# A change to a kernel

A Trainium2 kernel in raw Bass. Each change is traced through the code before it is run; then its result is given, and at the end why.

## The inputs

From the reference program:

~~~python
kernel_name = 'mk_vit_tower_d2_tok_img1024_r4_36c0ed'
~~~

The reference program's inputs, by name, type and shape:

~~~text
x: float32 [64, 3, 84, 84]
L0_tok_pixel_masks: float32 [4, 1, 168, 168]
L0_tok_conv_w: float32 [256, 3, 14, 14]
L0_tok_class_emb: float32 [256]
L0_tok_la_ln_q_g: float32 [256]
L0_tok_la_ln_q_b: float32 [256]
L0_tok_la_wq: float32 [256, 256]
L0_tok_la_ln_kv_g: float32 [256]
L0_tok_la_ln_kv_b: float32 [256]
L0_tok_la_wkv: float32 [256, 512]
L0_tok_la_proj_w: float32 [256, 256]
L0_tok_la_proj_b: float32 [256]
L0_tok_ga_ln_q_g: float32 [256]
L0_tok_ga_ln_q_b: float32 [256]
L0_tok_ga_wq: float32 [256, 256]
L0_tok_ga_ln_kv_g: float32 [256]
L0_tok_ga_ln_kv_b: float32 [256]
L0_tok_ga_wkv: float32 [256, 512]
L0_tok_ga_proj_w: float32 [256, 256]
L0_tok_ga_proj_b: float32 [256]
L0_tok_mod_w: float32 [256, 256]
L0_tok_mod_b: float32 [256]
L0_attn_w_attn: float32 [768, 256]
L0_attn_w_proj: float32 [256, 256]
L0_ffn_router: float32 [256, 8]
L0_ffn_experts_gate: float32 [8, 256, 128]
L0_ffn_experts_up: float32 [8, 256, 128]
L0_ffn_experts_down: float32 [8, 128, 256]
L0_ffn_shared_gate: float32 [256, 256]
L0_ffn_shared_up: float32 [256, 256]
L0_ffn_shared_down: float32 [256, 256]
L1_attn_Wq: float32 [256, 256]
L1_attn_Wk: float32 [256, 256]
L1_attn_Wv: float32 [256, 256]
L1_attn_Wo: float32 [256, 256]
L1_ffn_w_gate: float32 [1024, 256]
L1_ffn_w_up: float32 [1024, 256]
L1_ffn_w_down: float32 [256, 1024]
~~~

## The kernel

This version passes the check below. Parts that the changes do not touch are left out, as marked.

~~~python
from contextlib import ExitStack
import numpy as np
import concourse.bass as bass
from concourse import mybir
F32 = mybir.dt.float32
BF16 = mybir.dt.bfloat16
ALU = mybir.AluOpType
ACT = mybir.ActivationFunctionType
AX = mybir.AxisListType
P = 128
C = 256
KC = C // P
NB = 64
T = 5
NTOK = NB * T
CONV_K = 3 * 14 * 14
CK = 5
CP = 120
NPATCH = 9
X_LOADS = [0, 1, 3, 6, 9, 12, 15, 18]
NT = 2 * NPATCH
LH, LD = 8, 32
HH = 8
HD = 16
E = 8
NM = E + 2
INNER = 1024
NI = INNER // P
EPS = 1e-5
MAGIC = 12582912.0
BLK = [0, 2, 1, 3, 4]
ROWS = [P, P, NB]
NEG = -3.0e38
C_ID, C_FOLD, C_IDX, C_COS, C_SIN, C_END = 0, 128, 192, 200, 264, 328
W_Q, W_KV, W_P, W_M, W_GQ, W_GKV, W_GP, W_END = 0, 256, 768, 1024, 1280, 1536, 2048, 2304
R_LAP, R_GAP, R_MOD, R_CLS = range(4)
G_LQ, G_LKV, G_GQ, G_GKV = 0, 2, 4, 6
# ... lines 38 to 62 left out
LN_ORDER = ([("tile", i) for i in range(9)] + [("q", 0)] + [("tile", i) for i in range(9, 14)] + [("cls", 0)]
            + [("tile", i) for i in range(14, 18)] + [("q", 1), ("lo", 0), ("at0", 0), ("lo", 1), ("at0", 1)]
            + [("moe", 0), ("moe", 1), ("at0", 2), ("moe", 2)] + [(n, j) for n in ("at1", "ffn") for j in range(3)])
LN = {k: i for i, k in enumerate(LN_ORDER)}
NLN = len(LN_ORDER)
TRUNK_NORMS = ("at0", "moe", "at1", "ffn")
XN = {k: i for i, k in enumerate(k for k in LN_ORDER if k[0] in TRUNK_NORMS)}
POOL_INTS = 1
NAB = 2 * P
MOE_ORDER = [8, 9] + list(range(E))
FIRST_QKV = (0, 2, 1, 3, 4)
XT_BANK = {"at0": (0, 0, 0), "moe": (0, 1, 2), "at1": (0, 1, 3)}
QKV_BANK = [(3, 7, 2, 6, 2), (6, 7, 0, 1, 2)]
YT_BANK = [(0, 1, 2), (4, 5, 4)]
AO_BANK = [(7, 6, 2), (6, 7, 5)]
def vit_tower(nc, xk, cw, cst, sel_in, fcols, frows, tokw, at0w, at0p, router, moe_gu, moe_d,
              at1w, at1p, ffg, ffu, ffd, out):
    with ExitStack() as ctx:
        def sb(name, shape, dt=F32):
            return ctx.enter_context(nc.sbuf_tensor(name, shape, dt))
        def sem(name):
            return ctx.enter_context(nc.semaphore(name))
        def bc(ap, axis, n):
            shape = list(ap.shape)
            shape.insert(axis, n)
            return ap.unsqueeze(axis).broadcast_to(shape)
        bank = [ctx.enter_context(nc.psum_tensor(f"bank{i}", [P, 512], F32)) for i in range(8)]
# ... lines 90 to 112 left out
        kvb = sb("kvb", [P, 6 + NPATCH, C])
        hm = sb("hm", [P, 2, INNER])
        act_m = sb("act_m", [P, 2, NAB + P])
        hqT = sb("hqT", [P, NI, P], BF16)
# ... lines 117 to 127 left out
        G = sb("G", [P, KC, LH])
# ... lines 129 to 144 left out
                names = "abcd"[:len(shape)]
                dims = dict(zip(names[1:], shape[1:]))
                got.append(part.rearrange(f"p ({' '.join(names)}) -> p {' '.join(names)}", **dims))
                at += n
            assert at <= whole.shape[1]
            return got
        ffw_sb, at1w_sb, at1p_sb, dn_sb = views(
            x_sb[:, :, :].rearrange("p c n -> p (c n)"), (3, 2 * INNER), (KC, 2, 3 * P), (KC, C), (NM, C))
        qkv, aprod, y, yT = views(kvb[:, :, :].rearrange("p i n -> p (i n)"), (T, 3 * P), (T, P), (T, P), (KC, NTOK))
        th, act_a = views(lnT[:, :, :, :].rearrange("p i c n -> p (i c n)"), (2, 512), (2, 512))
        ffq_sb, xn, xT = views(pe[:, :, :].rearrange("p i n -> p (i n)"), (3, 2 * INNER, BF16), (3, C), (KC, NTOK))
        xqT, rot = views(prod[:, :, :].rearrange("p t n -> p (t n)"), (KC, NTOK, BF16), (2, 2 * HH, HD))
        gateq = ffq_sb[:, 0, :].rearrange("p (c n) -> p c n", c=KC)
        upq = ffq_sb[:, 1, :].rearrange("p (c n) -> p c n", c=KC)
        downq = ffq_sb[:, 2, :].rearrange("p (c n) -> p c n", c=NI)
        h = sb("h", [P, 3, C])
        S = sb("S", [P, T, HH, T])
        S1 = sb("S1", [P, T, HH])
        lg = sb("lg", [P, 3, E])
        rt = sb("rt", [P, 5, 3, E])
        rs = sb("rs", [P, 3, 3])
        c3 = sb("c3", [P, 2, 3, E], BF16)
        c3T = sb("c3T", [3 * E, NAB], BF16)
        cc = sb("cc", [P, E // 2])
        junk = sb("junk", [P, 2 * INNER], BF16)
        wsum = sb("wsum", [P, 5])
        wsc = sb("wsc", [P, 5])
        winv = sb("winv", [P, 5])
        wf = sb("wf", [P, 2])
        fx = sb("fx", [P, 8, 3])
        hmx = sb("hmx", [P, 3])
        stats = sb("stats", [P, NLN, 6])
        mv = sb("mv", [P, NLN, 2])
        veps = sb("veps", [P, NLN])
        rstd = sb("rstd", [P, NLN])
        nhalf = sb("nhalf", [P, 1])
        magic = sb("magic", [P, 2])
        ld_cst, ld_sel, ld_fc, ld_fr = (sem(n) for n in ("ld_cst", "ld_sel", "ld_fc", "ld_fr"))
        ld_x = [sem(f"ld_x{i}") for i in range(7)]
        ld_cw = [sem(f"ld_cw{i}") for i in range(2)]
        ld_tq, ld_tkv, ld_tp, ld_tg = (sem(n) for n in ("ld_tq", "ld_tkv", "ld_tp", "ld_tg"))
        ld_at0, ld_rt, ld_at1 = sem("ld_at0"), sem("ld_rt"), sem("ld_at1")
        ld_gu = [sem(f"ld_gu{i}") for i in range(3)]
        ld_dn = sem("ld_dn")
        ld_ff = sem("ld_ff")
        chain = sem("chain")
        pchain = sem("pchain")
        var_ready, rstd_ready = sem("var_ready"), sem("rstd_ready")
        consts_ready = sem("consts_ready")
        xh_ready = sem("xh_ready")
        norm_ready = sem("norm_ready")
        red_added = sem("red_added")
        pe_step = {k: sem("pe_" + k) for k in
                   ("conv", "T", "kv", "K", "V", "clsT", "gq", "qT", "q", "aggT", "proj", "loT", "mod",
                    "lnloT", "gv", "gs", "pT", "fold", "cls", "sumA")}
        ev = {k: sem("ev_" + k) for k in
              ("conv", "T", "kv", "clsT", "gq", "qT", "q", "aggT", "proj", "loT", "mod", "lnloT",
               "gs", "pgv", "pT", "fold", "cls", "sumA")}
        local_exp, local_arg = sem("local_exp"), sem("local_arg")
        scored = sem("scored")
        agg_ready = sem("agg_ready")
        g_ready = sem("g_ready")
        gexp, garg = sem("gexp"), sem("garg")
        gp_ready = sem("gp_ready")
        abs_done = sem("abs_done")
        intA = sem("intA")
        scaledB, intB = sem("scaledB"), sem("intB")
        xn_ready = sem("xn_ready")
        xnT_done, xT_ready = sem("xnT_done"), sem("xT_ready")
        qkv_done, qkv_ready = sem("qkv_done"), sem("qkv_ready")
        at_arg, at_exp = sem("at_arg"), sem("at_exp")
        rot_ready, rot_used = sem("rot_ready"), sem("rot_used")
        probs_ready = sem("probs_ready")
        y_ready, yT_done, yT_ready, ao_done = sem("y_ready"), sem("yT_done"), sem("yT_ready"), sem("ao_done")
        h_ready = sem("h_ready")
        rt_done, rt_arg, rt_exp, c3_ready, c3T_done, c3T_ready = (
            sem(n) for n in ("rt_done", "rt_arg", "rt_exp", "c3_ready", "c3T_done", "c3T_ready"))
        coef_done = sem("coef_done")
        acc_done = sem("acc_done")
        gu_done, th_ready, gu_used, act_ready, dn_done = (
            sem(n) for n in ("gu_done", "th_ready", "gu_used", "act_ready", "dn_done"))
        cgu_done, cth_ready, chid_ready, chT_done, cact_ready, cdn_done, cc_ready = (
            sem(n) for n in ("cgu_done", "cth_ready", "chid_ready", "chT_done", "cact_ready", "cdn_done", "cc_ready"))
        scB_ready = sem("scB_ready")
        xq_ready, xqT_done, xqT_ready = sem("xq_ready"), sem("xqT_done"), sem("xqT_ready")
        hs_ready = sem("hs_ready")
        fg_done, fth_ready, fg_used = sem("fg_done"), sem("fth_ready"), sem("fg_used")
        hq_ready, hqT_done, hqT_ready, fd_done = sem("hq_ready"), sem("hqT_done"), sem("hqT_ready"), sem("fd_done")
        tscale_ready = sem("tscale_ready")
        stored = sem("stored")
        STEPS = tokenizer_steps()
        block = ctx.enter_context(nc.Block())
        @block.sync
        def _(sp):
            xmain = xk.rearrange("(c p) n -> p c n", p=CP)
            cmain = cw.rearrange("(c p) n -> p c n", p=CP)
            def load_x(g):
                cols = slice(X_LOADS[g] * P, X_LOADS[g + 1] * P)
                sp.dma_start(x_sb[0:CP, :, cols], xmain[:, :, cols]).then_inc(ld_x[g], 16)
            load_x(0)
            sp.dma_start(cw_sb[:, 0:2, :], cmain[:, 0:2, :]).then_inc(ld_cw[0], 16)
            sp.dma_start(cw_sb[:, 2:CK, :], cmain[:, 2:CK, :]).then_inc(ld_cw[1], 16)
            load_x(1)
            load_x(2)
            sp.dma_start(fc[:, :, :], fcols).then_inc(ld_fc, 16)
            sp.dma_start(cst_sb[:, :], cst).then_inc(ld_cst, 16)
            load_x(3)
            sp.dma_start(tw[:, :, W_Q:W_KV], tokw[:, :, W_Q:W_KV]).then_inc(ld_tq, 16)
            sp.dma_start(tw[:, :, W_KV:W_P], tokw[:, :, W_KV:W_P]).then_inc(ld_tkv, 16)
            load_x(4)
            sp.dma_start(at0w_sb[:, :, :, :], at0w).then_inc(ld_at0, 16)
            sp.dma_start(at0p_sb[:, :, :], at0p).then_inc(ld_at0, 16)
            load_x(5)
            sp.dma_start(fr[:, :, :], bc(frows, 0, P)).then_inc(ld_fr, 16)
            load_x(6)
            sp.dma_start(tw[:, :, W_GQ:W_END], tokw[:, :, W_GQ:W_END]).then_inc(ld_tg, 16)
            sp.dma_start(tw[:, :, W_P:W_GQ], tokw[:, :, W_P:W_GQ]).then_inc(ld_tp, 16)
            sp.dma_start(router_sb[:, :, :], router).then_inc(ld_rt, 16)
            sp.dma_start(sel[:, :, :], sel_in).then_inc(ld_sel, 16)
            sp.dma_start(gu_sb[:, 8:10], moe_gu[:, 8:10]).then_inc(ld_gu[0], 16)
            sp.dma_start(gu_sb[:, 0:4], moe_gu[:, 0:4]).then_inc(ld_gu[1], 16)
            sp.dma_start(gu_sb[:, 4:8], moe_gu[:, 4:8]).then_inc(ld_gu[2], 16)
            sp.wait_ge(pe_step["conv"], NT)
            sp.dma_start(dn_sb[:, :, :], moe_d).then_inc(ld_dn, 16)
            for i, w in enumerate((ffg, ffu, ffd)):
                sp.dma_start(ffw_sb[:, i, :], w).then_inc(ld_ff, 16)
            sp.dma_start(at1w_sb[:, :, :, :], at1w).then_inc(ld_at1, 16)
            sp.dma_start(at1p_sb[:, :, :], at1p).then_inc(ld_at1, 16)
            for s in (0, 2, 1, 3, 4):
                j, half = BLK[s] // 2, BLK[s] % 2
                sp.wait_ge(h_ready, 9 + j + 1)
                sp.dma_start(out[:, s, :], h[half * NB:(half + 1) * NB, j, :]).then_inc(stored, 16)
            sp.wait_ge(stored, 16 * T)
        @block.tensor
        def _(te):
            def mm(o, l, r, c, n):
                return te.matmul(o, l, r, start=(c == 0), stop=(c == n - 1))
            def keep_warm(b, n):
                for _ in range(n):
                    te.matmul(bank[b][:, 0:P], ones[:, :], ones[:, :], start=True, stop=True)
            def turn(o, src, np_):
                for c in range(KC):
                    last = te.transpose(o[:, c, 0:np_], src[0:np_, c * P:(c + 1) * P], ident[0:np_, 0:np_])
                return last
            def chunks(b, n=P):
                return bank[b][:, 0:KC * P].rearrange("p (c n) -> p c n", c=KC)
            def conv(i):
                if i in X_LOADS:
                    te.wait_ge(ld_x[X_LOADS.index(i)], 16)
                if i >= 2:
                    te.wait_ge(ev["conv"], i - 1)
                cols = slice(i * P, (i + 1) * P)
                for c in range(CK):
                    if i == 0 and c in (0, 2):
                        te.wait_ge(ld_cw[c // 2], 16)
                    last = mm(bank[i % 2][:, 0:C], x_sb[0:CP, c, cols], cw_sb[:, c, :], c, CK)
                last.then_inc(pe_step["conv"], 1)
            def tile_T(i):
                te.wait_ge(norm_ready, i + 1)
                if i >= 2:
                    te.wait_ge(ev["T"], i - 1)
                if i == 0:
                    te.wait_ge(ld_cst, 16)
                turn(chunks(2 + i % 2), pe[:, i, :], P).then_inc(pe_step["T"], 1)
            def key_value(u, i, c0, c1):
                if u == 0:
                    te.wait_ge(ld_tkv, 16)
                te.wait_ge(ev["T"], i + 1)
                if u >= 2:
                    te.wait_ge(ev["kv"], u - 1)
                for c in range(KC):
                    last = mm(bank[4 + u % 2][:, 0:c1 - c0], lnT[:, i % NPATCH, c, :], tw[:, c, W_KV + c0:W_KV + c1], c, KC)
                return last
            def tile_kv(i):
                key_value(i, i, 0, 2 * C).then_inc(pe_step["kv"], 1)
            def tile_k(i):
                key_value(i, i, 0, C).then_inc(pe_step["K"], 1)
            def tile_v(i):
                key_value(i + NPATCH, i, C, 2 * C).then_inc(pe_step["V"], 1)
            def cls_T(_):
                te.wait_ge(ld_cst, 16)
                te.wait_ge(xh_ready, 2)
                te.wait_ge(ev["qT"], 1)
                turn(chunks(6), xh[:, 2, :], P).then_inc(pe_step["clsT"], 1)
# ... lines 329 to 335 left out
            def q_T(w):
                te.wait_ge(xh_ready, 1 + 2 * w)
                if w:
                    te.wait_ge(ev["aggT"], 1)
                turn(chunks(6), xh[:, w, :], P).then_inc(pe_step["qT"], 1)
# ... lines 341 to 348 left out
            def sum_a(_):
                te.wait_ge(abs_done, 2)
                te.wait_ge(consts_ready, 5)
                mm(bank[7][:, 0:2], ones[:, :], wsum[:, 0:2], 0, 1).then_inc(pe_step["sumA"], 1)
            def agg_T(w):
                te.wait_ge(agg_ready, w + 1)
                te.wait_ge(ev["lnloT"] if w else ev["clsT"], 1)
                turn(chunks(6), agg[:, :], P).then_inc(pe_step["aggT"], 1)
# ... lines 357 to 364 left out
            def lo_T(w):
                te.wait_ge(ev["proj"], w + 1)
                te.wait_ge(ev["aggT"] if w else ev["qT"], 2)
                turn(chunks(6), lo[:, w, :], P).then_inc(pe_step["loT"], 1)
            def mod(w):
                te.wait_ge(ev["loT"], w + 1)
                te.wait_ge(ev["proj"] if w else ev["q"], 2)
                for c in range(KC):
                    last = mm(bank[7][:, 0:C], loT[:, c, :], tw[:, c, W_M:W_GQ], c, KC)
                last.then_inc(pe_step["mod"], 1)
            def lnlo_T(w):
                te.wait_ge(xh_ready, 4 + w)
                te.wait_ge(ev["loT"], w + 1)
                turn(chunks(6), xh[:, w, :], P).then_inc(pe_step["lnloT"], 1)
# ... lines 379 to 399 left out
            def fold_halves(_):
                te.wait_ge(ev["pgv"], 1)
                for c in range(KC):
                    for w in range(2):
                        last = mm(bank[5][:, c * NB:(c + 1) * NB], pgv[:, w, c * P:(c + 1) * P], fold, w, 2)
                last.then_inc(pe_step["fold"], 1)
            def cls_out(_):
                te.wait_ge(ev["fold"], 1)
                for c in range(KC):
                    last = mm(bank[5][0:NB, C:2 * C], gfold[:, c, :], tw[:, c, W_GP:W_END], c, KC)
                last.then_inc(pe_step["cls"], 1)
            def tokens_T(n, j):
                te.wait_ge(xn_ready, XN[n, j] + 1)
                turn(chunks(XT_BANK[n][j]), xn[:, j, :], ROWS[j]).then_inc(xnT_done, 1)
# ... lines 414 to 421 left out
            def first_T(j):
                if j == 0:
                    te.wait_ge(ev["conv"], NT)
                else:
                    te.wait_ge(xT_ready, 1 if j == 1 else XN["moe", 0] + 1)
                tokens_T("at0", j)
# ... lines 428 to 446 left out
            def project(layer, j, wp):
                te.wait_ge(yT_ready, 3 * layer + (2 if j < 2 else 3))
                for c in range(KC):
                    last = mm(bank[AO_BANK[layer][j]][0:ROWS[j], 0:C], yT[:, c, j * P:j * P + ROWS[j]],
                              wp[:, c, :], c, KC)
                last.then_inc(ao_done, 1)
# ... lines 453 to 479 left out
            def coef_T():
                te.wait_ge(c3_ready, 1)
                bankb = bank[3][0:3 * E, 0:P].bitcast(BF16)
                for j in range(2):
                    last = te.transpose(bankb[:, j * P:(j + 1) * P], c3[:, j, :, :].rearrange("p a e -> p (a e)"), identb[:, :])
                last.then_inc(c3T_done, 1)
# ... lines 486 to 533 left out
            def class_T(q):
                te.wait_ge(chid_ready, q + 1)
                te.transpose(bank[4 + q % 2][:, 2 * P:3 * P], act_a[:, q % 2, NAB:NAB + P], ident).then_inc(chT_done, 1)
# ... lines 537 to 544 left out
            tokens_T("moe", 1)
            gate_up(0)
            route_logits(0)
            first_T(2)
            gate_up(1)
            first_qkv(4)
            gate_up(2)
            down(0)
            gate_up(3)
            down(1)
            te.wait_ge(ld_sel, 16)
            te.wait_ge(consts_ready, 5)
            coef_T()
            coef_rows(2)
            for i in range(4, NM):
                gate_up(i)
                if i == 6:
                    project(0, 2, at0p_sb)
                if i == 8:
                    route_logits(1)
                coef_rows(i - 1)
                down(i - 2)
                if i == 5:
                    y_T(0, 2)
                if i == 7:
                    tokens_T("moe", 2)
            class_gate_up(0)
            coef_rows(NM - 1)
            down(NM - 2)
            class_gate_up(1)
            down(NM - 1)
            class_T(0)
            class_T(1)
            class_down(0)
            class_gate_up(2)
            class_down(1)
            class_gate_up(3)
            te.wait_ge(ld_at1, 32)
            te.wait_ge(h_ready, 4)
            tokens_T("at1", 0)
            class_T(2)
            te.wait_ge(h_ready, 5)
            tokens_T("at1", 1)
            class_T(3)
            token_qkv(1, 0, at1w_sb)
            token_qkv(1, 1, at1w_sb)
            class_down(2)
            class_gate_up(4)
            class_down(3)
            token_qkv(1, 2, at1w_sb)
            class_T(4)
            token_qkv(1, 3, at1w_sb)
            class_down(4)
            keep_warm(3, 18)
            te.wait_ge(at_arg, 3)
            keep_warm(3, 2)
            tokens_T("at1", 2)
            token_qkv(1, 4, at1w_sb)
            keep_warm(3, 3)
            y_T(1, 0)
            keep_warm(3, 4)
            y_T(1, 1)
            project(1, 0, at1p_sb)
            project(1, 1, at1p_sb)
            keep_warm(3, 6)
            te.wait_ge(h_ready, 8)
            keep_warm(3, 10)
            def grid_T(j):
                te.wait_ge(xq_ready, j + 1)
                if j == 2:
                    te.wait_ge(xqT_ready, 2)
                turn(chunks(min(6 + j, 7)), xn[:, j, :], ROWS[j]).then_inc(xqT_done, 1)
            def ff_up(k):
                j, half = k // 2, k % 2
                te.wait_ge(xqT_ready, j + 1)
                if k >= 2:
                    te.wait_ge(fg_used, k - 1)
                for gu, wq in enumerate((gateq, upq)):
                    for c in range(KC):
                        last = mm(bank[2 * gu + k % 2][0:ROWS[j], :], xqT[:, c, j * P:j * P + ROWS[j]],
                                  wq[:, c, half * 512:(half + 1) * 512], c, KC)
                last.then_inc(fg_done, 1)
            def ff_down(j):
                r = ROWS[j]
                for half in range(2):
                    te.wait_ge(hs_ready, 2 * j + half + 1)
                    if j == 0 and half:
                        te.wait_ge(h_ready, 9)
                    if j:
                        te.wait_ge(hqT_ready, 2 * j - 1 + half)
                    for c in range(NI // 2):
                        k = half * NI // 2 + c
                        last = te.transpose(bank[4 + half][:, c * P:c * P + r], hm[0:r, j % 2, k * P:(k + 1) * P],
                                            ident[0:r, 0:r])
                    last.then_inc(hqT_done, 1)
                if j == 1:
                    te.wait_ge(xqT_ready, 3)
                if j == 2:
                    te.wait_ge(h_ready, 10)
                for c in range(NI):
                    if c % (NI // 2) == 0:
                        te.wait_ge(hqT_ready, 2 * j + 1 + c // (NI // 2))
                    last = mm(bank[6 + j % 2][0:r, 0:C], hqT[:, c, 0:r], downq[:, c, :], c, NI)
                last.then_inc(fd_done, 1)
            te.wait_ge(intB, 6)
            grid_T(0)
            ff_up(0)
            ff_up(1)
            grid_T(1)
            y_T(1, 2)
            project(1, 2, at1p_sb)
            ff_up(2)
            ff_up(3)
            ff_down(0)
            grid_T(2)
            ff_up(4)
            ff_up(5)
            ff_down(1)
            ff_down(2)
        @block.scalar
        def _(ac):
            def copy(o, i):
                return ac.activation(o, i, ACT.Copy)
            def chunks(b):
                return bank[b][:, 0:KC * P].rearrange("p (c n) -> p c n", c=KC)
            def affine(o, b, g):
                for c in range(KC):
                    last = ac.activation(o(c), chunks(b)[:, c, :], ACT.Identity,
                                         bias=fc[:, g + 1, c:c + 1], scale=fc[:, g, c:c + 1])
                return last
            def conv(i):
                ac.wait_ge(pe_step["conv"], i + 1)
                copy(pe[:, i, :], bank[i % 2][:, 0:C]).then_inc(ev["conv"], 1)
            def tile_T(i):
                ac.wait_ge(pe_step["T"], i + 1)
                if i == 0:
                    ac.wait_ge(ld_fc, 16)
                if i >= NPATCH:
                    ac.wait_ge(pe_step["kv"], i - NPATCH + 1)
                affine(lambda c: lnT[:, i % NPATCH, c, :], 2 + i % 2, G_LKV).then_inc(ev["T"], 1)
            def tile_kv(i):
                ac.wait_ge(pe_step["kv"], i + 1)
                if i >= 6:
                    ac.wait_ge(scored, i // 3 - 1)
                k, v = i % 6, 6 + i
                copy(kvb[:, k:v + 1:v - k, :], bank[4 + i % 2][:, :].rearrange("p (a n) -> p a n", a=2)
                     ).then_inc(ev["kv"], 1)
            def tile_k(i):
                ac.wait_ge(pe_step["K"], i - NPATCH + 1)
                ac.wait_ge(scored, i // 3 - 1)
                copy(kvb[:, i % 6, :], bank[4 + i % 2][:, 0:C]).then_inc(ev["kv"], 1)
            def tile_v(i):
                ac.wait_ge(pe_step["V"], i - NPATCH + 1)
                ac.wait_ge(agg_ready, 1)
                copy(kvb[:, 6 + i - NPATCH, :], bank[4 + (i + NPATCH) % 2][:, 0:C]).then_inc(ev["kv"], 1)
            def cls_T(_):
                ac.wait_ge(pe_step["clsT"], 1)
                affine(lambda c: clsT[:, c, :], 6, G_GQ).then_inc(ev["clsT"], 1)
            def cls_q(_):
                ac.wait_ge(pe_step["gq"], 1)
                copy(gq[:, :], bank[7][:, 0:C]).then_inc(ev["gq"], 1)
            def q_T(w):
                if w == 0:
                    ac.wait_ge(ld_fc, 16)
                ac.wait_ge(pe_step["qT"], w + 1)
                if w:
                    ac.wait_ge(pe_step["q"], w)
                affine(lambda c: qlnT[:, c, :], 6, G_LQ).then_inc(ev["qT"], 1)
            def q_mm(w):
                ac.wait_ge(pe_step["q"], w + 1)
                ac.activation(q_sb[:, w, :], bank[7][:, 0:C], ACT.Copy, scale=float(C) ** -0.5).then_inc(ev["q"], 1)
            def exp_local(w):
                ac.wait_ge(local_arg, w + 1)
                ac.activation(sc[:, :, :], sc[:, :, :], ACT.Exp).then_inc(local_exp, 1)
            def agg_T(w):
                ac.wait_ge(pe_step["aggT"], w + 1)
                copy(aggT[:, :, :], chunks(6)).then_inc(ev["aggT"], 1)
            def lo_T(w):
                ac.wait_ge(pe_step["loT"], w + 1)
                copy(loT[:, :, :], chunks(6)).then_inc(ev["loT"], 1)
            def lnlo_T(w):
                ac.wait_ge(pe_step["lnloT"], w + 1)
                affine(lambda c: lnloT[:, c, w, :], 6, G_GKV).then_inc(ev["lnloT"], 1)
            def abs_sums(lots, first):
                for n, (i, src) in enumerate(lots):
                    if first + n:
                        ac.wait_ge(abs_done, first + n)
                    ac.activation(junk[:, 0:src.shape[1]], src, ACT.Abs, accum_out=wsum[:, i:i + 1]).then_inc(abs_done, 1)
            def abs_b(k):
                ac.wait_ge(ld_ff, 48)
                abs_sums([(2 + k, ffw_sb[:, k, :])], 2 + k)
            def abs_a(_):
                ac.wait_ge(ld_at0, 32)
                abs_sums([(0, at0w_flat), (1, at0p_flat)], 0)
            def exp_global(_):
                ac.wait_ge(garg, 1)
                ac.activation(gsc[:, :, :], gsc[:, :, :], ACT.Exp, scale=float(C) ** -0.5).then_inc(gexp, 1)
            def fold_halves(_):
                ac.wait_ge(pe_step["fold"], 1)
                copy(gfold[:, :, :], bank[5][:, 0:KC * NB].rearrange("p (c n) -> p c n", c=KC)).then_inc(ev["fold"], 1)
            def tokens_T(n, j):
                ac.wait_ge(xnT_done, XN[n, j] + 1)
                r = ROWS[j]
                copy(xT[:, :, j * P:j * P + r], chunks(XT_BANK[n][j])[:, :, 0:r]).then_inc(xT_ready, 1)
            def token_qkv(layer, n, s):
                ac.wait_ge(qkv_done, T * layer + n + 1)
                copy(qkv[:, s, :], bank[QKV_BANK[layer][s]][:, 0:3 * P]).then_inc(qkv_ready, 1)
            def exp_scores(layer, k):
                part = S[:, 0:4, :, :] if k == 0 else S[:, 4, :, :]
                ac.wait_ge(at_arg, 2 * layer + k + 1)
                ac.activation(part, part, ACT.Exp, scale=wf[:, 0:1] if layer == 0 else HD ** -0.5).then_inc(at_exp, 1)
# ... lines 756 to 775 left out
            def route_exp(part):
                t = ((0, 2), (2, 3))[part]
                ac.wait_ge(rt_arg, part + 1)
                ac.activation(lg[:, t[0]:t[1], :], lg[:, t[0]:t[1], :], ACT.Exp).then_inc(rt_exp, 1)
            def coef_T():
                ac.wait_ge(c3T_done, 1)
                copy(c3T[:, :], bank[3][0:3 * E, 0:P].bitcast(BF16)).then_inc(c3T_ready, 1)
            def gate_tanh(i):
                ac.wait_ge(gu_done, i + 1)
                if i >= 2:
                    ac.wait_ge(gu_used, i - 1)
                ac.activation(th[:, i % 2, 0:NAB], bank[4 + i % 2][:, 0:NAB], ACT.Tanh, scale=0.5).then_inc(th_ready, 1)
            def class_tanh(q):
                ac.wait_ge(cgu_done, q + 1)
                ac.activation(th[:, q % 2, NAB:NAB + P], bank[4 + q % 2][:, 0:P], ACT.Tanh, scale=0.5
                              ).then_inc(cth_ready, 1)
            def class_T(q):
                ac.wait_ge(chT_done, q + 1)
                if q >= 2:
                    ac.wait_ge(cdn_done, q - 1)
                copy(act_m[:, q % 2, NAB:NAB + P], bank[4 + q % 2][:, 2 * P:3 * P]).then_inc(cact_ready, 1)
# ... lines 797 to 799 left out
            gate_tanh(1)
            token_qkv(0, 4, 4)
            abs_b(2)
            gate_tanh(2)
            gate_tanh(3)
            coef_T()
            exp_scores(0, 1)
            for i in range(4, NM):
                gate_tanh(i)
                if i == 8:
                    route_exp(1)
                if i == 4:
                    ac.wait_ge(scB_ready, 1)
                k, part = (i - 4) // 2, slice((i % 2) * INNER, (i % 2 + 1) * INNER)
                ac.activation(ffw_sb[:, k, part], ffw_sb[:, k, part], ACT.Copy,
                              scale=winv[:, 2 + k:3 + k]).then_inc(scaledB, 1)
                if i == 5:
                    y_T(0, 2)
                if i == 7:
                    tokens_T("moe", 2)
            class_tanh(0)
            class_tanh(1)
            class_T(0)
            class_T(1)
            class_tanh(2)
            class_tanh(3)
            tokens_T("at1", 0)
            class_T(2)
            tokens_T("at1", 1)
            class_T(3)
            token_qkv(1, 0, 0)
            token_qkv(1, 1, 1)
            class_tanh(4)
            token_qkv(1, 2, 2)
            class_T(4)
            token_qkv(1, 3, 3)
            exp_scores(1, 0)
            tokens_T("at1", 2)
            token_qkv(1, 4, 4)
            y_T(1, 0)
            y_T(1, 1)
            exp_scores(1, 1)
            ac.activation(junk[:, 0:1], magic[:, 0:1], ACT.Silu).then_inc(abs_done, 1)
            def grid_T(j):
                ac.wait_ge(xqT_done, j + 1)
                ac.activation(xqT[:, :, j * P:j * P + ROWS[j]], chunks(min(6 + j, 7))[:, :, 0:ROWS[j]], ACT.Identity,
                              bias=magic[:, 1:2]).then_inc(xqT_ready, 1)
            def ff_tanh(k):
                j = k // 2
                ac.wait_ge(fg_done, k + 1)
                ac.wait_ge(tscale_ready, j + 1)
                if k >= 2:
                    ac.wait_ge(fg_used, k - 1)
                r = ROWS[j]
                ac.activation(th[0:r, k % 2, :], bank[k % 2][0:r, :], ACT.Silu,
                              scale=fx[0:r, 3, j:j + 1]).then_inc(fth_ready, 1)
            def ff_grid(j):
                r = ROWS[j]
                ac.wait_ge(hq_ready, j + 1)
                for half in range(2):
                    o = hm[0:r, j % 2, half * 512:(half + 1) * 512]
                    ac.activation(o, o, ACT.Identity, bias=magic[0:r, 0:1], scale=fx[0:r, 6, j:j + 1]).then_inc(hs_ready, 1)
            def ff_T(j):
                r = ROWS[j]
                for half in range(2):
                    ac.wait_ge(hqT_done, 2 * j + half + 1)
                    if j:
                        ac.wait_ge(fd_done, j)
                    ac.activation(hqT[:, half * NI // 2:(half + 1) * NI // 2, 0:r],
                                  bank[4 + half][:, :].rearrange("p (c n) -> p c n", c=NI // 2)[:, :, 0:r],
                                  ACT.Identity, bias=magic[:, 1:2]).then_inc(hqT_ready, 1)
            grid_T(0)
            ff_tanh(0)
            ff_tanh(1)
            grid_T(1)
            y_T(1, 2)
            ff_tanh(2)
            ff_grid(0)
            ff_tanh(3)
            ff_T(0)
            grid_T(2)
            ff_tanh(4)
            ff_tanh(5)
            ff_grid(1)
            ff_T(1)
            ff_grid(2)
            ff_T(2)
        @block.gpsimd
        def _(po):
            links = [0]
            def link(ins):
                links[0] += 1
                ins.then_inc(pchain, 1)
                po.wait_ge(pchain, links[0])
            po.memset(nhalf[:, :], -0.5).then_inc(consts_ready, 1)
            po.memset(ones[:, :], 1.0).then_inc(consts_ready, 1)
            po.memset(magic[:, 0:1], MAGIC).then_inc(consts_ready, 1)
            po.memset(magic[:, 1:2], -MAGIC).then_inc(consts_ready, 1)
            po.memset(S[:, :, :, :], NEG).then_inc(consts_ready, 1)
            po.wait_ge(consts_ready, 5)
            def root(key):
                r = ROWS[key[1]] if key[0] in ("at0", "moe", "at1", "ffn") else P
                i = LN[key]
                po.wait_ge(var_ready, i + 1)
                link(po.tensor_scalar(veps[0:r, i:i + 1], mv[0:r, i, 1:2], EPS, None, ALU.add))
                po.tensor_tensor(rstd[0:r, i:i + 1], veps[0:r, i:i + 1], nhalf[0:r, :], ALU.pow).then_inc(rstd_ready, 1)
            def add_patch(i):
                w, t = i // NPATCH, i % NPATCH
                if t == 0:
                    return
                po.wait_ge(ev["conv"], i + 1)
                if t > 1:
                    po.wait_ge(red_added, 8 * w + t - 1)
                po.tensor_tensor(red[:, w, :], pe[:, i, :], pe[:, i - 1, :] if t == 1 else red[:, w, :],
                                 ALU.add).then_inc(red_added, 1)
            def class_values(layer):
                po.wait_ge(probs_ready, layer + 1)
                v = qkv[:, :, 2 * P:3 * P].rearrange("p s (h d) -> p s h d", d=HD)
                pr = bc(S[:, T - 1, :, :].rearrange("p h s -> p s h"), 3, HD)
                link(po.tensor_tensor(aprod[:, :, :].rearrange("p s (h d) -> p s h d", d=HD), v, pr, ALU.mult))
                for s in range(1, T):
                    last = po.tensor_tensor(y[:, T - 1, :], aprod[:, 0, :] if s == 1 else y[:, T - 1, :], aprod[:, s, :],
                                            ALU.add)
                    if s < T - 1:
                        link(last)
                last.then_inc(y_ready, 1)
            for key in LN_ORDER:
                if key == ("at1", 0):
                    break
                if key == ("moe", 2):
                    class_values(0)
                if key[0] == "tile" and key[1] < NT - 2:
                    add_patch(key[1])
                if key in (("tile", NT - 3), ("tile", NT - 2)):
                    add_patch(key[1] + 1)
                root(key)
            for u in range(POOL_INTS):
                k, part = u // 2, slice((u % 2) * INNER, (u % 2 + 1) * INNER)
                po.wait_ge(scaledB, u + 1)
                w = ffw_sb[:, k, part]
                link(po.tensor_scalar(w, w, MAGIC, MAGIC + 1.0, ALU.add, ALU.min))
                po.tensor_scalar(ffq_sb[:, k, part], w, MAGIC - 1.0, MAGIC, ALU.max, ALU.subtract).then_inc(intB, 1)
            for j in range(2):
                root(("at1", j))
            def swap_halves(s):
                half = HD // 2
                v = qkv[:, s, 0:2 * P].rearrange("p (g d) -> p g d", d=HD)
                sin = cst_sb[:, C_SIN + HD * (s - 1):C_SIN + HD * s]
                if s > 2:
                    po.wait_ge(rot_used, s - 2)
                po.wait_ge(qkv_ready, T + s + 1)
                po.tensor_tensor(rot[:, s % 2, :, 0:half], v[:, :, half:HD], bc(sin[:, 0:half], 1, 2 * HH),
                                 ALU.mult).then_inc(rot_ready, 1)
                po.tensor_tensor(rot[:, s % 2, :, half:HD], v[:, :, 0:half], bc(sin[:, half:HD], 1, 2 * HH),
                                 ALU.mult).then_inc(rot_ready, 1)
            for s in range(1, T):
                if s == T - 1:
                    root(("at1", 2))
                swap_halves(s)
            for j in range(2):
                root(("ffn", j))
            class_values(1)
            root(("ffn", 2))
        @block.vector
        def _(ve):
            links = [0]
            def link(ins):
                links[0] += 1
                ins.then_inc(chain, 1)
                ve.wait_ge(chain, links[0])
            def chunks(b):
                return bank[b][:, 0:KC * P].rearrange("p (c n) -> p c n", c=KC)
            def ln_stats(key, src, r=P):
                i = LN[key]
                link(ve.bn_stats(stats[0:r, i, :], src))
                ve.bn_aggr(mv[0:r, i, :], stats[0:r, i, :]).then_inc(var_ready, 1)
            def ln_norm(key, dst, src, r=P):
                i = LN[key]
                ve.wait_ge(rstd_ready, i + 1)
                return ve.tensor_scalar(dst, src, mv[0:r, i, 0:1], rstd[0:r, i:i + 1], ALU.subtract, ALU.mult)
            def class_row():
                ve.wait_ge(ld_fr, 16)
                ln_stats(("cls", 0), fr[:, R_CLS, :])
                ve.tensor_tensor(clsb[:, :], fr[0:NB, R_CLS, :], fr[0:NB, R_GAP, :], ALU.add)
                ln_norm(("cls", 0), xh[:, 2, :], fr[:, R_CLS, :]).then_inc(xh_ready, 1)
            def stats_tile(i):
                ve.wait_ge(ev["conv"], i + 1)
                ln_stats(("tile", i), pe[:, i, :])
            def norm_tile(i):
                w, t = i // NPATCH, i % NPATCH
                ve.wait_ge(red_added, 8 * w + max(t, 1))
                ln_norm(("tile", i), pe[:, i, :], pe[:, i, :]).then_inc(norm_ready, 1)
            def query_stats(w):
                ve.wait_ge(red_added, 8 * w + 8)
                link(ve.tensor_scalar(red[:, w, :], red[:, w, :], 1.0 / NPATCH, None, ALU.mult))
                ln_stats(("q", w), red[:, w, :])
            def query_norm(w):
                ln_norm(("q", w), xh[:, w, :], red[:, w, :]).then_inc(xh_ready, 1)
            def class_query():
                ve.wait_ge(ev["gq"], 1)
                link(ve.tensor_tensor(gprod[:, :, :], tw[:, :, W_GKV:W_GKV + C], bc(gq[:, :], 1, KC), ALU.mult))
                ve.tensor_reduce(G[:, :, :], gprod[:, :, :].rearrange("p c (h d) -> p c h d", d=LD), AX.X,
                                 ALU.add).then_inc(g_ready, 1)
# ... lines 1003 to 1012 left out
            def window_softmax(w):
# ... lines 1014 to 1018 left out
                link(ve.tensor_reduce(z, by_head, AX.X, ALU.add))
                link(ve.reciprocal(z, z))
                link(ve.tensor_tensor(sc[:, :, :], sc[:, :, :], bc(z, 1, NPATCH), ALU.mult))
            def weigh(t0, t1):
                return ve.tensor_tensor(prod[:, t0:t1, :].rearrange("p t (h d) -> p t h d", d=LD),
                                        kvb[:, 6 + t0:6 + t1, :].rearrange("p t (h d) -> p t h d", d=LD),
                                        bc(sc[:, t0:t1, :], 3, LD), ALU.mult)
            def window_values_first():
                ve.tensor_reduce(agg[:, :], prod[:, 0:NPATCH, :].rearrange("p t f -> p f t"), AX.X, ALU.add
                                 ).then_inc(agg_ready, 1)
                ve.wait_ge(agg_ready, 1)
# ... lines 1030 to 1046 left out
            def local_norm(w):
                ve.wait_ge(pe_step["qT"], w + 1)
                ln_norm(("lo", w), xh[:, w, :], lo[:, w, :]).then_inc(xh_ready, 1)
            def trunk_rows(w):
                ve.wait_ge(pe_step["mod"], w + 1)
                ve.tensor_tensor(h[:, w, :], bank[7][:, 0:C], fr[:, R_MOD, :], ALU.add).then_inc(ev["mod"], 1)
                ve.wait_ge(ev["mod"], w + 1)
                ln_stats(("at0", w), h[:, w, :])
            def trunk_norm(w):
                if w == 0:
                    ve.wait_ge(pe_step["T"], NT)
                ln_norm(("at0", w), xn[:, w, :], h[:, w, :]).then_inc(xn_ready, 1)
            def scales_a():
# ... lines 1060 to 1063 left out
                link(last)
                link(ve.reciprocal(winv[:, 0:2], wsc[:, 0:2]))
                link(ve.tensor_scalar(wf[:, 0:1], wsc[:, 0:1], wsc[:, 0:1], HD ** -0.5, ALU.mult, ALU.mult))
                ve.tensor_tensor(wf[:, 1:2], wsc[:, 0:1], wsc[:, 1:2], ALU.mult).then_inc(ev["sumA"], 1)
            def clipped_integers(o, w, top):
                link(ve.tensor_scalar(w, w, MAGIC, MAGIC + top, ALU.add, ALU.min))
                return ve.tensor_scalar(o, w, MAGIC - top, MAGIC, ALU.max, ALU.subtract)
            def integers_a():
                for i, w in enumerate((at0w_flat, at0p_flat)):
                    link(ve.tensor_scalar(w, w, winv[:, i:i + 1], MAGIC, ALU.mult, ALU.add))
                    link(ve.tensor_scalar(w, w, MAGIC - 2.0, MAGIC + 2.0, ALU.max, ALU.min))
                    ve.tensor_scalar(w, w, MAGIC, None, ALU.subtract).then_inc(intA, 1)
            for i in range(NT):
                stats_tile(i)
# ... lines 1078 to 1129 left out
            def softmax_part(k):
                t0, t1 = ((0, 4), (4, 5))[k]
                return (S[:, t0:t1, :, :].rearrange("p t h s -> p (t h) s"),
                        S1[:, t0:t1, :].rearrange("p t h -> p (t h)"))
            def softmax_shift(k):
                rows, m = softmax_part(k)
                link(ve.tensor_reduce(m, rows, AX.X, ALU.max))
                ve.tensor_tensor(rows, rows, bc(m, 2, T), ALU.subtract).then_inc(at_arg, 1)
            def softmax_divide(layer, k):
                rows, m = softmax_part(k)
                ve.wait_ge(at_exp, 2 * layer + k + 1)
                link(ve.tensor_reduce(m, rows, AX.X, ALU.add))
                link(ve.reciprocal(m, m))
                return ve.tensor_tensor(rows, rows, bc(m, 2, T), ALU.mult)
            def values(layer, t):
# ... lines 1145 to 1174 left out
            for t in range(4):
                values(0, t)
            link(ve.reciprocal(gsm[:, 2, :], gsm[:, 1, :]))
            ve.tensor_tensor(gsc[:, :, :], gsc[:, :, :], bc(gsm[:, 2, :], 1, 4), ALU.mult).then_inc(gp_ready, 1)
            ve.wait_ge(pe_step["pT"], 1)
# ... lines 1180 to 1187 left out
            def expert_norm(j):
                r = ROWS[j]
                ve.wait_ge(xnT_done, XN["at0", j] + 1)
                ln_norm(("moe", j), xn[0:r, j, :], h[0:r, j, :], r).then_inc(xn_ready, 1)
            def route(part):
# ... lines 1193 to 1206 left out
                def probabilities():
                    ve.wait_ge(rt_exp, part + 1)
                    link(ve.tensor_reduce(z, lgp, AX.X, ALU.add))
                    link(ve.reciprocal(z, z))
                    link(ve.tensor_tensor(prob, lgp, bc(z, 2, E), ALU.mult))
                def choose(k):
# ... lines 1213 to 1239 left out
            def expert(i):
# ... lines 1241 to 1245 left out
                if i >= 2:
# ... lines 1247 to 1251 left out
                    if i == 2:
                        link(ve.tensor_scalar(wsc[:, 2:5], bank[3][:, 384:387], 1.0 / (C * INNER), 1e-5,
                                              ALU.mult, ALU.max))
                        ve.reciprocal(winv[:, 2:5], wsc[:, 2:5]).then_inc(scB_ready, 1)
                    ve.tensor_tensor(act_m[:, i % 2, 0:NAB], a, bank[3][:, 0:NAB], ALU.mult).then_inc(act_ready, 1)
                else:
# ... lines 1258 to 1266 left out
            def clear_scores():
                ve.wait_ge(y_ready, T)
                link(ve.memset(S[:, :, :, :], NEG))
            def integers_b(u):
                k, part = u // 2, slice((u % 2) * INNER, (u % 2 + 1) * INNER)
                ve.wait_ge(scaledB, u + 1)
                clipped_integers(ffq_sb[:, k, part], ffw_sb[:, k, part], 1.0).then_inc(intB, 1)
# ... lines 1274 to 1279 left out
            def attention_norm(j):
                r = ROWS[j]
                ln_norm(("at1", j), xn[0:r, j, :], h[0:r, j, :], r).then_inc(xn_ready, 1)
# ... lines 1283 to 1292 left out
            expert(1)
            probabilities()
            choose(0)
            choose(1)
            split()
            shift, probabilities, choose, halves = route(1)
            beside = {2: [lambda: softmax_divide(0, 1).then_inc(probs_ready, 1)],
                      5: [lambda: add_attention(0, 2)], 6: [lambda: expert_norm(2), clear_scores],
                      7: [shift], 8: [probabilities, lambda: choose(0)], 9: [lambda: choose(1), halves]}
            for i in range(2, NM):
                expert(i)
                for part in beside.get(i, []):
                    part()
            class_expert(0)
            ve.wait_ge(cc_ready, 1)
            class_expert(1)
            add_experts(0)
            add_experts(1)
            attention_norm(0)
            attention_norm(1)
            class_expert(2)
            class_expert(3)
            integers_b(1)
            integers_b(2)
            score(1, 1, 0)
            integers_b(3)
            score(1, 2, 1)
            class_expert(4)
            integers_b(4)
            integers_b(5)
            score(1, 3, 2)
            add_experts(2)
            score(1, 4, 3)
            softmax_shift(0)
            attention_norm(2)
            link(softmax_divide(1, 0))
            for t in range(4):
                values(1, t)
            score(1, 5, 4)
            softmax_shift(1)
            ve.memset(fx[:, 0, :], 1.0)
            add_attention(1, 0)
            add_attention(1, 1)
            softmax_divide(1, 1).then_inc(probs_ready, 1)
            amax, sx, unit, gscale, least, hsize, sh, fo = (fx[:, i] for i in range(8))
            def grid_tokens(j0, j1):
                cols = slice(j0, j1)
                for j in range(j0, j1):
                    r = ROWS[j]
                    ln_norm(("ffn", j), xn[0:r, j, :], h[0:r, j, :], r).then_inc(xn_ready, 1)
                for j in range(j0, j1):
                    r = ROWS[j]
                    ve.wait_ge(xn_ready, 9 + j + 1)
                    last = ve.tensor_reduce(amax[0:r, j:j + 1], xn[0:r, j, :], AX.X, ALU.max, apply_absolute_value=True)
                link(last)
                link(ve.tensor_scalar(amax[:, cols], amax[:, cols], 1.0 / 127.0, 1e-5 / 127.0, ALU.mult, ALU.max))
                link(ve.reciprocal(sx[:, cols], amax[:, cols]))
                for j in range(j0, j1):
                    r = ROWS[j]
                    ve.tensor_scalar(xn[0:r, j, :], xn[0:r, j, :], sx[0:r, j:j + 1], MAGIC, ALU.mult, ALU.add
                                     ).then_inc(xq_ready, 1)
                for j in range(j0, j1):
                    ve.tensor_scalar(gscale[:, j:j + 1], amax[:, j:j + 1], wsc[:, 2:3], None, ALU.mult
                                     ).then_inc(tscale_ready, 1)
                    last = ve.tensor_scalar(unit[:, j:j + 1], amax[:, j:j + 1], wsc[:, 3:4], None, ALU.mult)
                return last
            def least_sizes(j0, j1, units):
                cols = slice(j0, j1)
                link(units)
                link(ve.reciprocal(least[:, cols], unit[:, cols]))
                link(ve.tensor_scalar(least[:, cols], least[:, cols], 1e-5 / 127.0, None, ALU.mult))
            def ff_act(k):
                j, half = k // 2, k % 2
                r = ROWS[j]
                ve.wait_ge(fth_ready, k + 1)
                if j == 2:
                    ve.wait_ge(hqT_done, 2)
                o = hm[0:r, j % 2, half * 512:(half + 1) * 512]
                ve.tensor_tensor(o, th[0:r, k % 2, :], bank[2 + k % 2][0:r, :], ALU.mult).then_inc(fg_used, 1)
            def ff_scale(j):
                r = ROWS[j]
                col = slice(j, j + 1)
                ve.wait_ge(fg_used, 2 * j + 2)
                link(ve.tensor_reduce(hmx[0:r, col], hm[0:r, j % 2, :], AX.X, ALU.max, apply_absolute_value=True))
                link(ve.tensor_scalar(hsize[0:r, col], hmx[0:r, col], 1.0 / 127.0, least[0:r, col], ALU.mult, ALU.max))
                ve.reciprocal(sh[0:r, col], hsize[0:r, col]).then_inc(hq_ready, 1)
                link(ve.tensor_scalar(fo[0:r, col], hsize[0:r, col], unit[0:r, col], wsc[0:r, 4:5], ALU.mult, ALU.mult))
            def ff_out(j):
                r = ROWS[j]
                ve.wait_ge(fd_done, j + 1)
                ve.scalar_tensor_tensor(h[0:r, j, :], bank[6 + j % 2][0:r, 0:C], fo[0:r, j:j + 1], h[0:r, j, :],
                                        ALU.mult, ALU.add).then_inc(h_ready, 1)
            grid_tokens(0, 1)
            least_sizes(0, 2, grid_tokens(1, 2))
            ff_act(0)
            ff_act(1)
            ff_scale(0)
            add_attention(1, 2)
            ff_act(2)
            least_sizes(2, 3, grid_tokens(2, 3))
            ff_act(3)
            ff_scale(1)
            ff_act(4)
            ff_act(5)
            ff_scale(2)
            ff_out(0)
            ff_out(1)
            ff_out(2)
def kernel(**inputs):
    import ml_dtypes
    import concourse.bacc as _bacc
    from concourse.bass_utils import run_bass_kernel_spmd as _run
    a = {k: np.asarray(v) for k, v in inputs.items()}
    def rows(w):
        return w.reshape(w.shape[0] // P, P, w.shape[1]).transpose(1, 0, 2)
    xk = a["x"].reshape(NB, 3, 2, 3, 14, 2, 3, 14).transpose(1, 4, 7, 5, 3, 6, 2, 0).reshape(CONV_K, NT * P)
    cw = a["L0_tok_conv_w"].reshape(C, CONV_K).T
    xk, cw = (np.concatenate([m, np.zeros((CK * CP - CONV_K, m.shape[1]), m.dtype)]) for m in (xk, cw))
    t = lambda n: a["L0_tok_" + n]
    tokw = rows(np.concatenate([t("la_wq"), t("la_wkv"), t("la_proj_w"), t("mod_w"), t("ga_wq"), t("ga_wkv"),
                                t("ga_proj_w")], axis=1))
    fcols = np.stack([t(n) for n in ("la_ln_q_g", "la_ln_q_b", "la_ln_kv_g", "la_ln_kv_b", "ga_ln_q_g", "ga_ln_q_b",
                                     "ga_ln_kv_g", "ga_ln_kv_b")]).reshape(8, KC, P).transpose(2, 0, 1)
    frows = np.stack([t("la_proj_b"), t("ga_proj_b"), t("mod_b"), t("class_emb")])
    def halves(w):
        return rows(w.T.reshape(C, 3, 2, P).transpose(0, 2, 1, 3).reshape(C, 6 * P)).reshape(P, KC, 2, 3 * P)
    at1 = np.concatenate([a["L1_attn_Wq"], a["L1_attn_Wk"], a["L1_attn_Wv"]])
    eg, eu = (a["L0_ffn_experts_" + n].transpose(1, 0, 2) for n in ("gate", "up"))
    sg, su = (a["L0_ffn_shared_" + n].reshape(C, 2, P) for n in ("gate", "up"))
    gu = np.stack([np.concatenate([eg, sg], axis=1), np.concatenate([eu, su], axis=1)], axis=2)
    moe_gu = gu.reshape(KC, P, NM, 2, P).transpose(1, 2, 3, 0, 4)
    moe_d = np.concatenate([a["L0_ffn_experts_down"], a["L0_ffn_shared_down"].reshape(2, P, C)]).transpose(1, 0, 2)
    cst = np.zeros((P, C_END), np.float32)
    cst[:, C_ID:C_ID + P] = np.eye(P)
    cst[:, C_FOLD:C_FOLD + NB] = np.tile(np.eye(NB), (2, 1))
    cst[:, C_IDX:C_IDX + E] = np.arange(E, 0, -1)
    freq = (1.0 / np.float32(10000.0) ** (np.arange(0, HD, 2, dtype=np.float32) / HD)).astype(np.float32)
    ang = np.arange(1, T, dtype=np.float32)[:, None] * freq[None, :]
    cst[:, C_COS:C_SIN] = np.concatenate([np.cos(ang), np.cos(ang)], axis=1).reshape(1, -1)
    cst[:, C_SIN:C_END] = np.concatenate([-np.sin(ang), np.sin(ang)], axis=1).reshape(1, -1)
    sel = np.zeros((3 * E, E, P), ml_dtypes.bfloat16)
    for k in range(3 * E):
        sel[k, k % E, :] = 1
    ins = {"xk": xk, "cw": cw, "cst": cst, "sel": sel, "fcols": fcols, "frows": frows, "tokw": tokw,
           "at0w": halves(a["L0_attn_w_attn"]), "at0p": rows(a["L0_attn_w_proj"].T), "router": rows(a["L0_ffn_router"]),
           "moe_gu": moe_gu, "moe_d": moe_d, "at1w": halves(at1), "at1p": rows(a["L1_attn_Wo"].T),
           "ffg": rows(a["L1_ffn_w_gate"].T).reshape(P, -1), "ffu": rows(a["L1_ffn_w_up"].T).reshape(P, -1),
           "ffd": rows(a["L1_ffn_w_down"].T).reshape(P, -1)}
    nc = _bacc.Bacc("TRN2", target_bir_lowering=False, num_devices=1)
    arrays, args = {}, []
    for name, v in ins.items():
        v = np.ascontiguousarray(v)
        arrays[f"in_{name}"] = v
        args.append(nc.dram_tensor(f"in_{name}", v.shape, mybir.dt.from_np(v.dtype), kind="ExternalInput").ap())
    out = nc.dram_tensor("out_0", (NB, T, C), F32, kind="ExternalOutput").ap()
    vit_tower(nc, *args, out)
    r = _run(nc, [arrays], core_ids=[0])
    return r.results[0]["out_0"]
~~~

## The check

Each version is built for the chip and then run in the instruction-level simulator with its race detector on. The run must end, and the outputs must be finite and agree with the reference within bounds. A version can fail by a data race, a semaphore race, a deadlock, NaN or inf, wrong values, a read of memory that it has not written, or a refusal by the build. The simulator fills memory that was never written with NaN and refuses most reads of bytes that still belong to an earlier tile.

## Change 1, to the kernel above

~~~diff
--- before.py
+++ after.py
@@ -227,7 +227,7 @@
             sem(n) for n in ("cgu_done", "cth_ready", "chid_ready", "chT_done", "cact_ready", "cdn_done", "cc_ready"))
         scB_ready = sem("scB_ready")
         xq_ready, xqT_done, xqT_ready = sem("xq_ready"), sem("xqT_done"), sem("xqT_ready")
-        hs_ready = sem("hs_ready")
+        hs_ready, last_hs_ready = sem("hs_ready"), sem("last_hs_ready")
         fg_done, fth_ready, fg_used = sem("fg_done"), sem("fth_ready"), sem("fg_used")
         hq_ready, hqT_done, hqT_ready, fd_done = sem("hq_ready"), sem("hqT_done"), sem("hqT_ready"), sem("fd_done")
         tscale_ready = sem("tscale_ready")
@@ -627,7 +627,10 @@
             def ff_down(j):
                 r = ROWS[j]
                 for half in range(2):
-                    te.wait_ge(hs_ready, 2 * j + half + 1)
+                    if j < 2:
+                        te.wait_ge(hs_ready, 2 * j + half + 1)
+                    else:
+                        te.wait_ge(last_hs_ready, half + 1)
                     if j == 0 and half:
                         te.wait_ge(h_ready, 9)
                     if j:
@@ -882,7 +885,6 @@
             ff_tanh(5)
             ff_grid(1)
             ff_T(1)
-            ff_grid(2)
             ff_T(2)
         @block.gpsimd
         def _(po):
@@ -1375,7 +1377,13 @@
                 ve.wait_ge(fg_used, 2 * j + 2)
                 link(ve.tensor_reduce(hmx[0:r, col], hm[0:r, j % 2, :], AX.X, ALU.max, apply_absolute_value=True))
                 link(ve.tensor_scalar(hsize[0:r, col], hmx[0:r, col], 1.0 / 127.0, least[0:r, col], ALU.mult, ALU.max))
-                ve.reciprocal(sh[0:r, col], hsize[0:r, col]).then_inc(hq_ready, 1)
+                if j < 2:
+                    ve.reciprocal(sh[0:r, col], hsize[0:r, col]).then_inc(hq_ready, 1)
+                else:
+                    link(ve.reciprocal(sh[0:r, col], hsize[0:r, col]))
+                    for half in range(2):
+                        o = hm[0:r, 0, half * 512:(half + 1) * 512]
+                        ve.tensor_scalar(o, o, sh[0:r, col], MAGIC, ALU.mult, ALU.add).then_inc(last_hs_ready, 1)
                 link(ve.tensor_scalar(fo[0:r, col], hsize[0:r, col], unit[0:r, col], wsc[0:r, 4:5], ALU.mult, ALU.mult))
             def ff_out(j):
                 r = ROWS[j]
~~~

### Trace

1. The diff, hunk by hunk.
 - Semaphores: `last_hs_ready` is created beside `hs_ready`.
 - TensorE `ff_down(j)`: for j < 2 the wait stays `hs_ready >= 2*j + half + 1`; for j = 2 it becomes `last_hs_ready >= half + 1`. It guards `hm[0:64, 0, ...]` before the transposes into banks 4 and 5.
 - ScalarE tail: the call `ff_grid(2)` goes, with its wait on `hq_ready` and two activations on `hm`.
 - VectorE `ff_scale(j)`: for j = 2 the reciprocal into `sh` becomes a link on `chain`, followed by two in-place `tensor_scalar` instructions on `hm[0:64, 0, half]`, each incrementing `last_hs_ready`.

2. Counts of the semaphores. `hs_ready`: `ff_grid(0)` and `ff_grid(1)` give 4 increments. The waits left on TensorE are 1, 2 (j = 0) and 3, 4 (j = 1), so all are met. `hq_ready`: `ff_scale(0)` and `ff_scale(1)` give 2, and `ff_grid` waits for 1 and 2. The third wait left with `ff_grid(2)`. `last_hs_ready`: two increments, waits for 1 and 2. No wait lacks an increment.

3. Can different increments meet one wait? `last_hs_ready >= 1` can be met only by the half 0 instruction, if the two VectorE instructions complete in order. The Trainium skill's page on TensorE describes VectorE as strict FIFO, and both increments are attached to engine instructions of that one queue. Half 0 writes columns 0:512, and TensorE's half 0 loop reads k = 0..3, which is columns 0:512. Half 1 needs 2 and reads k = 4..7, columns 512:1024. The halves match.

4. Which slot of `hm`? The new code has literal 0; `ff_act(4)` and `ff_act(5)` write `hm[0:r, j % 2, ...]` with j = 2, so slot 0. `ff_down(2)` reads `hm[0:r, j % 2, ...]`, slot 0 as well. The row count is `ROWS[2]` = 64 in all three places. The bytes agree.

5. Does VectorE read settled data? `ff_scale(2)` begins with `ve.wait_ge(fg_used, 6)`, and the six increments come from `ff_act(0)` to `ff_act(5)`, so both halves of slot 0 are complete. The reduce that reads all 1024 columns is linked, hence finished before the in-place write. `hsize` is linked, then `link(ve.reciprocal(sh...))` makes VectorE wait for `chain` before the pointer scalar `sh[0:r, col]` is read. The skill's VectorE page warns that such a [P,1] operand is stale without a semaphore; the link supplies it. This read-after-write is closed.

6. Neighbours of the new pair. After them comes the linked `fo` instruction, which reads `hsize` (linked earlier), `unit[:, 2]` and `wsc[:, 4:5]`. `unit` was linked in `least_sizes(2, 3, ...)` through `link(units)`. `fo` writes `fx` row 7 while the pair reads `fx` row 6: disjoint. Half 0 and half 1 write disjoint columns. The `chain` counter: the added link increments `links[0]` and the semaphore together, and the pair touches neither, so the later link waits keep their exact values.

7. Old accesses of slot 0 by other engines. `ff_grid(0)` on ScalarE read and wrote slot 0. TensorE waited `hs_ready` 1 and 2, transposed it and raised `hqT_done` to 2; `ff_act(4)` and `ff_act(5)` hold `ve.wait_ge(hqT_done, 2)`. The new VectorE writes come after those, so both the ScalarE writes and TensorE reads for j = 0 are ordered before. `ff_grid(1)` and `ff_down(1)` work on slot 1, disjoint from the new writes even when they overlap in time.

8. What ordering did the removed ScalarE block carry? TensorE's wait on `hs_ready` 5 also implied that ScalarE had finished `ff_T(1)`. The question is whether banks 4 and 5 can now be overwritten while `ff_T(1)` reads them. For j = 2 `te.wait_ge(hqT_ready, 2 * j - 1 + half)` is 3 for half 0 and 4 for half 1. `hqT_ready` 3 is the completion of `ff_T(1)` half 0, reading bank 4; 4 is half 1, reading bank 5. Both banks are still guarded in their own right.

9. `hqT` reuse: `ff_T(2)` waits for `hqT_done` 5 and 6 and for `fd_done` 2, so the matmuls of `ff_down(1)` have finished reading `hqT` before it is overwritten. `ff_down(2)` matmuls wait for `hqT_ready` 5 and 6. None of this came through `ff_grid(2)`. Bank 6 for j = 2 is protected by `te.wait_ge(h_ready, 10)`, met by `ff_out(0)` after nine earlier increments.

10. A cycle? VectorE order is `ff_act(5)`, `ff_scale(2)`, `ff_out(0)`. `ff_scale(2)` needs only `fg_used` and `chain`. It then frees the transposes of `ff_down(2)`, whose matmuls wait for `h_ready` 10. `ff_out(0)` waits for `fd_done` 1, produced by `ff_down(0)`, earlier in TensorE order. ScalarE goes from `ff_T(1)` to `ff_T(2)`, waiting for TensorE's transposes, which no longer depend on ScalarE beyond `hqT_ready` 4. `ff_act(4)` still needs `ff_tanh(4)`, which sits before `ff_grid(1)`, which needs `hq_ready` 2 from `ff_scale(1)`, issued by VectorE before `ff_act(4)`. There is no loop.

11. Values. The activation computed `fma(hm, sh, MAGIC)`; the new instruction computes `hm * sh`, then adds `MAGIC`, with fp32 arithmetic. MAGIC is 1.5 * 2^23, so the sum rounds to an integer either way. The difference is an intermediate rounding of the product, which can only move a value within about one fp32 ulp of a half-integer. At most a stray level of 127 changes. `grid_tokens` makes its integers with the same pair, `sx[0:r, j:j + 1], MAGIC, ALU.mult, ALU.add`. The later `bias=magic[:, 1:2]` in `ff_T(2)` removes MAGIC as before. The `sh` index matches too: `fx` row 6 is `sh` in the unpacking and `fx[0:r, 6, j:j + 1]` in `ff_grid`.

12. Legality. fp32 SBUF input and output at partition 0, a [64, 1] fp32 pointer scalar in SBUF at the same start partition, and an immediate. The output equals the input exactly, so the 2-port mode hazard of partial overlap, which the skill's VectorE page describes, does not arise: each element is read and written at its own address. One semaphore is added; the printed declarations come to 133, against the 256 on the core, of which some are reserved. No memory grows.

13. Left out lines: `add_attention`, `expert` and others are untouched by the diff, and `h_ready` 9 rests on `add_attention(1, 2)`, which precedes `ff_scale(2)` on VectorE.

14. Weighing: nothing found fails. The riskiest new access is VectorE's in-place write of `hm` slot 0 followed by TensorE's transpose; it is closed by `te.wait_ge(last_hs_ready, half + 1)` on one side and `ve.wait_ge(hqT_done, 2)` on the other. The dropped indirect ordering on banks 4 and 5 is held by `hqT_ready` 3 and 4. The forecast is a pass, with slight residual doubt over rounding at ties.

Verdict before the run: it passes the check (chance of passing: 96 in 100).

### Result

The version passed the check.

## Why change 1 passed

A near version failed with a semaphore race:

~~~text
SemaphoreRace: DVE (I-2426) increments semaphore 222:hs_ready from 4 to 5 and is not ordered after PE (I-925)'s wait for it >= 3, which can be met by Activation (I-1358) (incremented it to 3) and also by this update: on hardware the wait may pass after either.
~~~

From that version to this one:

~~~diff
--- before.py
+++ after.py
@@ -228,5 +228,5 @@
         scB_ready = sem("scB_ready")
         xq_ready, xqT_done, xqT_ready = sem("xq_ready"), sem("xqT_done"), sem("xqT_ready")
-        hs_ready = sem("hs_ready")
+        hs_ready, last_hs_ready = sem("hs_ready"), sem("last_hs_ready")
         fg_done, fth_ready, fg_used = sem("fg_done"), sem("fth_ready"), sem("fg_used")
         hq_ready, hqT_done, hqT_ready, fd_done = sem("hq_ready"), sem("hqT_done"), sem("hqT_ready"), sem("fd_done")
@@ -628,5 +628,8 @@
                 r = ROWS[j]
                 for half in range(2):
-                    te.wait_ge(hs_ready, 2 * j + half + 1)
+                    if j < 2:
+                        te.wait_ge(hs_ready, 2 * j + half + 1)
+                    else:
+                        te.wait_ge(last_hs_ready, half + 1)
                     if j == 0 and half:
                         te.wait_ge(h_ready, 9)
@@ -1381,5 +1384,5 @@
                     for half in range(2):
                         o = hm[0:r, 0, half * 512:(half + 1) * 512]
-                        ve.tensor_scalar(o, o, sh[0:r, col], MAGIC, ALU.mult, ALU.add).then_inc(hs_ready, 1)
+                        ve.tensor_scalar(o, o, sh[0:r, col], MAGIC, ALU.mult, ALU.add).then_inc(last_hs_ready, 1)
                 link(ve.tensor_scalar(fo[0:r, col], hsize[0:r, col], unit[0:r, col], wsc[0:r, 4:5], ALU.mult, ALU.mult))
             def ff_out(j):
~~~

The change moves the last in-place step on `hm[0:64, 0, ...]` from ScalarE to VectorE, so the third token group's ready signal has a new producer. The easiest break is in the signal's count.

In the near version both engines incremented `hs_ready`. VectorE reaches its pair after `ve.wait_ge(fg_used, 6)`. Those increments need `ff_tanh(4)` and `ff_tanh(5)`, which ScalarE issues before `ff_grid(1)`. Nothing printed makes the pair follow `ff_grid(1)` or TensorE's `hs_ready >= 3`. That wait could therefore be met by VectorE's increment while slot 1 of `hm` is not yet scaled. The message names exactly this: the DVE increment is unordered with the PE wait for `>= 3`, which Activation also meets.

The deciding rule here is that an increment which a wait did not count, but which could also meet it, must be ordered after that wait or after the increments that the wait counted. In this version `ff_grid(0)` and `ff_grid(1)` alone raise `hs_ready`, to 4. VectorE uses `.then_inc(last_hs_ready, 1)`, read by `te.wait_ge(last_hs_ready, half + 1)`. The two increments come from one queue, which the skill calls strict FIFO.

The data are guarded separately: `ve.wait_ge(hqT_done, 2)` frees slot 0, the link on the reciprocal settles `sh`, and `hqT_ready` 3 and 4 protect banks 4 and 5. In the kernel before the change, ScalarE was the only producer of `hs_ready`.

The trace in hindsight. The forecast was right. Steps 2 and 3 decided it: `hs_ready` has four increments, all from ScalarE, against waits 1 to 4, and `last_hs_ready` has two from VectorE against waits 1 and 2. The trace did not say what sharing `hs_ready` would have done; the near run supplies that. The pass settles, for this check, the doubt in step 11 over ties in rounding, and it agrees with steps 8 and 9 on the order once carried by `ff_grid(2)`. Step 13 rests on the left-out body of `add_attention` for the ninth `h_ready`. Behaviour on a chip was not run.

To carry over. When part of a counted signal's work moves to another engine, check whether the new producer's increment is ordered neither after an earlier wait on that count nor after the increments that the wait counted. Also check that each wait the removed block carried is still held by another line.
